# A change to a kernel

A Trainium2 kernel in raw Bass. Each change is traced through the code before it is run; then its result is given, and at the end why.

## The inputs

From the reference program:

~~~python
kernel_name = 'mk_seq_preln_d2_jaxref_r4_3c6320'
~~~

The reference program's inputs, by name, type and shape:

~~~text
L0_attn_x: float32 [16, 512, 256]
L0_attn_Wq: float32 [256, 256]
L0_attn_bq: float32 [256]
L0_attn_Wk: float32 [256, 256]
L0_attn_Wv: float32 [256, 256]
L0_attn_bv: float32 [256]
L0_attn_Wo: float32 [256, 256]
L0_attn_bo: float32 [256]
L0_ffn_w1_w: float32 [1024, 256]
L0_ffn_w1_s: float32 [1024]
L0_ffn_w2_w: float32 [1024, 256]
L0_ffn_w2_s: float32 [1024]
L0_ffn_h1_w: float32 [1024, 1024]
L0_ffn_h1_s: float32 [1024]
L0_ffn_h2_w: float32 [1024, 1024]
L0_ffn_h2_s: float32 [1024]
L0_ffn_w3_w: float32 [256, 1024]
L0_ffn_w3_s: float32 [256]
L1_attn_w_q: float32 [256, 256]
L1_attn_b_q: float32 [256]
L1_attn_w_k: float32 [256, 256]
L1_attn_b_k: float32 [256]
L1_attn_w_v: float32 [256, 256]
L1_attn_b_v: float32 [256]
L1_attn_w_out: float32 [256, 256]
L1_attn_b_out: float32 [256]
L1_ffn_weight: float32 [256, 256]
L1_ffn_aux_weight1: float32 [256, 256]
L1_ffn_aux_weight2: float32 [256, 256]
L1_ffn_bias: float32 [256]
~~~

## The kernel

This version passes the check below. Parts that the changes do not touch are left out, as marked.

~~~python
from contextlib import ExitStack
import numpy as np
import concourse.bass as bass
from concourse import mybir
F32 = mybir.dt.float32
F32R = mybir.dt.float32r
U16 = mybir.dt.uint16
I32 = mybir.dt.int32
ALU = mybir.AluOpType
ACT = mybir.ActivationFunctionType
AX = mybir.AxisListType
P = 128
D = 256
KD = D // P
HID = 1024
KH = HID // P
S = 512
NB = S // P
T = 16
HEAD = 16
HT = S // 2
HB = HT // P
PAIRS = KH // 2
SLOTS = 4
WHOLES = 2
RING = 4
EPS = 1e-5
LOOK = 2048
SQUARED = 768
STATS = {"ln_stats": 3, "ln_pow": 1}
ADDS = {
# ... lines 32 to 38 left out
    "AST": {**STATS, "a_tile": 1},
    "ANO": {"xn_ready": NB},
    "AB": {"bias_added": 1},
    "CST": STATS,
    "CNO": {"xn_ready": NB},
# ... lines 44 to 48 left out
    "AKV": {"att_fill": 1, "k_silu": 1, "phik_ready": 1},
    "AQ": {"att_fill": 2, "phiq_hi": 2, "phiq_ready": 2},
    "AS": {"att_fill": 1},
    "AM": {"att_fill": 1, "m_hi_ready": 1},
    "AO": {"att_fill": 2},
    "CV": {"att_fill": 2, "v_hi_ready": 2},
    "CZ": {"att_fill": 2, "z_hi_ready": 2},
# ... lines 56 to 58 left out
    "CF": {"att_fill": 4, "tanh_done": 4, "out_ready": 1},
    "SCALE": {},
    "PREP": {"split_hi": 2, "split_lo": 2},
    "WIDE": {},
    "FOLD0": {"att_fill": 3},
    "TAKE0": {"fold_hi": 2},
    "FOLD1": {"att_fill": 3},
    "TAKE1": {"fold_hi": 1},
    "LOOK": {"look_max": 1, "look_sum": 1},
    "CHECK": {"att_fill": 1},
}
NOT_SEMAPHORES = {"ffn_fill", "att_fill", "a_tile"}
def added(step):
    kind, number, _ = step
    return ADDS[f"{kind}{number}" if kind in ("FOLD", "TAKE") else kind]
def steps_from(plan):
    steps = []
    for word in plan.split():
        who, _, name = word.rpartition(":")
        kind = name.rstrip("0123456789")
        digits = name[len(kind):]
        steps.append((kind, int(digits) if digits else 0, who))
    return steps
PLAN = steps_from("""
    U0 c:CST U1 U2 U3 c:CNO G0 c:T c:CB c:CQ G1 c:CV c:CZ G2 c:CS0 G3 c:CP0 c:CS1 c:CS2 c:CO0 c:CP1 c:CS3
    H0 c:CO1 c:CP2 H1 c:CO2 BST1 c:CP3 BNO1 a:AST H2 c:CO3 c:DST H3 BT1 c:DNO W0 c:T a:ANO U0 U1 c:CF a:T
    U2 U3 a:AB a:AKV0 a:AKV1 a:AKV2 G0 a:AKV3 G1 G2 a:AS a:AQ a:AM G3 a:AO H0 H1 n:BST0 n:BNO0 H2 H3 n:BT0
    W1""")
def only(*whose):
    return [s for s in PLAN if s[2] in whose]
def with_checks(steps, behind):
    out, behind = [], dict(behind)
    for s in steps:
        out.append(s)
        out += steps_from(behind.pop(s[:2], ""))
    return out
CHECKED = ["w12", "h1", "h2", "w3"]
def total(steps):
    out = {}
    for s in steps:
        for name, n in added(s).items():
            out[name] = out.get(name, 0) + n
    return out
LOOKS = [2 * KD * HID // LOOK, KH * HID // LOOK, KH * HID // LOOK, KH * D // LOOK]
class Counts:
    def __init__(self, start, rate=None, it=None):
        self.now, self.rate, self.it = dict(start), rate or {}, it
        self.seen = {}
    def value(self, name, k=0):
        v = self.now.get(name, 0) + k
        r = self.rate.get(name, 0)
        return v if self.it is None or not r else self.it * r + v
    def bank(self, ring, k):
        v = self.now.get(ring, 0) + k
        n, r = v // RING + 1, self.rate.get(ring, 0) // RING
        return v % RING, (n if self.it is None or not r else self.it * r + n)
    def ago(self, ring, kind, j):
        return self.seen[kind, j].get(ring, 0) - self.now.get(ring, 0)
    def ahead(self, step):
        self.seen[step[:2]] = dict(self.now)
        for name, n in added(step).items():
            self.now[name] = self.now.get(name, 0) + n
STAGE_OF = {"AST": "A", "BST": "B", "CST": "C", "DST": "C"}
def before(value):
    return None if isinstance(value, int) and value <= 1 else value - 1
PROLOGUE = steps_from("""
    a:AST a:ANO a:AB PREP a:T a:AKV0 SCALE a:AKV1 a:AKV2 a:AKV3 a:AS a:AQ a:AM a:AO FOLD0 WIDE
    n:BST0 n:BNO0 TAKE0 n:BT0 FOLD1 LOOK00 TAKE1 LOOK01 CHECK0 LOOK10 LOOK11""")
FIRST = with_checks(only("", "a", "n"), {
    ("U", 1): "LOOK12", ("U", 2): "LOOK13", ("U", 3): "CHECK1", ("G", 0): "LOOK20", ("G", 1): "LOOK21 LOOK22",
    ("G", 2): "LOOK23", ("G", 3): "CHECK2 LOOK30", ("H", 0): "CHECK3"})
BODY = PLAN
LAST = only("", "c")
TAIL = only("c")
def build(nc, a):
    with ExitStack() as ctx:
        def sb(name, shape, dt=F32):
            return ctx.enter_context(nc.sbuf_tensor(name, shape, dt))
        def sem(name):
            return ctx.enter_context(nc.semaphore(name))
        banks = {r: [ctx.enter_context(nc.psum_tensor(f"{r}_{b}", [P, 512], F32)) for b in range(RING)]
                 for r in ("ffn_fill", "att_fill")}
        w12 = sb("w12", [P, 2, KD, HID], F32R)
        h1 = sb("h1", [P, KH, HID], F32R)
        h2 = sb("h2", [P, KH, HID], F32R)
        w3 = sb("w3", [P, KH, D], F32R)
        checked = [w12[:].rearrange("p a k n -> p (a k n)"), h1[:].rearrange("p k n -> p (k n)"),
                   h2[:].rearrange("p k n -> p (k n)"), w3[:].rearrange("p k n -> p (k n)")]
        def hi_lo(name, shape):
            return [sb(f"{name}_{part}", shape, F32R) for part in ("hi", "lo")]
        wq = hi_lo("wq", [P, KD, D])
        wkv = hi_lo("wkv", [P, KD, 2 * D])
        wo = sb("wo", [P, KD, D])
        wz = hi_lo("wz", [P, KD, D])
        wvo = hi_lo("wvo", [P, KD, D])
        wf = hi_lo("wf", [P, KD, D])
        scales = sb("scales", [P, 4, KH])
        cols = sb("cols", [P, 4, KD])
        scaled_bq = sb("scaled_bq", [P, KD])
        z_bias = sb("z_bias", [P, KD + 1])
        rows = sb("rows", [P, 6, D])
        bv_row, bo_row, s3_row, bout_row, fb_row, u_row = (rows[:, r, :] for r in range(6))
        ident = sb("ident", [P, P])
        ones = sb("ones", [P, P])
        head_mask = sb("head_mask", [P, P])
        x = sb("x", [P, SLOTS, NB, D])
        xn_b = sb("xn_b", [P, HB, D])
        half_hi = sb("half_hi", [P, KD, HT], F32R)
        half_lo = sb("half_lo", [P, KD, HT], F32R)
        act_hi = [sb(f"act{n}_hi", [P, KH, HT], F32R) for n in range(2)]
        act_lo = [sb(f"act{n}_lo", [P, KH, HT], F32R) for n in range(2)]
        gated = sb("gated", [P, 2, 2, HT])
        whole = sb("whole", [P, WHOLES, 2, HT])
        w_tmp = xn_b
        xn = sb("xn", [P, NB, D])
        silu_q = xn[:].rearrange("p (k b) d -> p k (b d)", k=KD)
        xt = hi_lo("xt", [P, KD, S])
        qz = hi_lo("qz", [P, KD, S])
        kv_b = sb("kv_b", [P, NB, D])
        m_parts = sb("m_parts", [P, 2, KD, D], F32R)
        m_sb = [m_parts[:, 0], m_parts[:, 1]]
        values = [sb("values_hi", [P, NB, D], F32R), m_parts[:].rearrange("p h k d -> p (h k) d")]
        prob = kv_b[:].rearrange("p (r a) d -> p r (a d)", r=2)
        prob_t = hi_lo("prob_t", [P, NB, P])
        kv = sb("kv", [P, KD, P])
        st = sb("st", [P, NB, 6])
        mv_of = {w: sb(f"mv_{w}", [P, NB, 2]) for w in "ABC"}
        var_eps_of = {w: sb(f"var_eps_{w}", [P, NB]) for w in "ABC"}
        rstd_of = {w: sb(f"rstd_{w}", [P, NB]) for w in "ABC"}
        minus_half = sb("minus_half", [P, NB])
        cq = sb("cq", [P, 2, NB])
        sm = sb("sm", [P, 5, NB])
        lowsum = sb("lowsum", [P, 4, 2 * max(LOOKS)])
        flag = sb("flag", [P, 5])
        raw_wkv = kv_b[:].rearrange("p (k a) d -> p k (a d)", k=KD)
        raw_wq = gated[:, 0]
        raw = [x[:, 1 + n // 2, 2 * (n % 2):2 * (n % 2) + 2, :] for n in range(6)]
        raw_q, raw_k, raw_v, raw_out, raw_f, raw_a1 = raw
        spare = whole[:].rearrange("p a b n -> p (a b n)")
        raw_a2 = spare[:, 0:512].rearrange("p (k n) -> p k n", k=KD)
        t1 = gated[:, 1]
        bk_wide = spare[:, 512:768].rearrange("p (k n) -> p k n", k=KD)
        bv_wide = spare[:, 768:1024].rearrange("p (k n) -> p k n", k=KD)
        squares = kv_b[:].rearrange("p a d -> p (a d)")
        full = {r: [sem(f"{r}_full{b}") for b in range(RING)] for r in banks}
        taken = {r: [sem(f"{r}_taken{b}") for b in range(RING)] for r in banks}
        names = sorted({n for increments in ADDS.values() for n in increments} - NOT_SEMAPHORES)
        s = {n: sem(n) for n in names}
        x_loaded, x_stored = sem("x_loaded"), sem("x_stored")
        a_loaded, c_loaded, small_loaded = sem("a_loaded"), sem("c_loaded"), sem("small_loaded")
        w_bounced = [sem(f"{n}_bounced") for n in CHECKED]
        w_loaded = [sem(f"{n}_loaded") for n in CHECKED]
        consts, wide, all_checked = sem("consts"), sem("wide"), sem("all_checked")
        start = {}
        phases = []
        for steps in (PROLOGUE, FIRST):
            phases.append(dict(start))
            for n, k in total(steps).items():
                start[n] = start.get(n, 0) + k
        phases.append(dict(start))
        rate = total(BODY)
        for n, k in rate.items():
            start[n] = start.get(n, 0) + k * (T - 2)
        phases.append(dict(start))
        for n, k in total(LAST).items():
            start[n] = start.get(n, 0) + k
        phases.append(dict(start))
        def steps_of(part, steps, counts, slots):
            for step in steps:
                part(step, counts, slots)
                counts.ahead(step)
        def walk_first(part):
            beginning = Counts(phases[0])
            steps_of(part, PROLOGUE, beginning, {"a": 0, "n": 0})
            steps_of(part, FIRST, beginning, {"": 0, "a": 1, "n": 1})
        def walk_rest(part):
            straight = Counts(phases[2])
            for it in range(T - 2):
                straight.seen = {}
                steps_of(part, BODY, straight, {"c": it % SLOTS, "": (it + 1) % SLOTS,
                                                "a": (it + 2) % SLOTS, "n": (it + 2) % SLOTS})
            straight.seen = {}
            steps_of(part, LAST, straight, {"c": (T - 2) % SLOTS, "": (T - 1) % SLOTS})
            straight.seen = {}
            steps_of(part, TAIL, straight, {"c": (T - 1) % SLOTS})
        def walk_rest_looped(eng, part):
            with nc.Fori(0, T - 2, engines=[eng.engine], hint_back_edge=True) as it:
                steps_of(part, BODY, Counts(phases[2], rate, it),
                         {"c": eng.snap(it % SLOTS), "": eng.snap((it + 1) % SLOTS),
                          "a": eng.snap((it + 2) % SLOTS), "n": eng.snap((it + 2) % SLOTS)})
            steps_of(part, LAST, Counts(phases[3]), {"c": (T - 2) % SLOTS, "": (T - 1) % SLOTS})
            steps_of(part, TAIL, Counts(phases[4]), {"c": (T - 1) % SLOTS})
        def walk(part):
            walk_first(part)
            walk_rest(part)
        def wait(eng, which, value):
            if value is not None and not (isinstance(value, int) and value <= 0):
                eng.wait_ge(which, value)
        def wait_apart(eng, which, value):
            if isinstance(value, int):
                eng.wait_ge(which, value)
            else:
                register = eng.to_reg(value)
                eng.wait_ge(consts, 7)
                eng.wait_ge(which, register)
        def to_fill(eng, c, ring, k):
            b, n = c.bank(ring, k)
            wait(eng, taken[ring][b], before(n))
            return banks[ring][b], full[ring][b]
        def filled(eng, c, ring, k):
            b, n = c.bank(ring, k)
            eng.wait_ge(full[ring][b], n)
            return banks[ring][b], taken[ring][b]
        def wait_taken(eng, c, ring, k):
            b, n = c.bank(ring, k)
            eng.wait_ge(taken[ring][b], n)
        two = lambda bank: bank[:].rearrange("p (a n) -> p a n", a=2)
        four = lambda bank: bank[:].rearrange("p (a n) -> p a n", a=4)
        def low_halves(j):
            halves = checked[j // 10].bitcast(U16).rearrange("p (n h) -> p n h", h=2)[:, :, 0]
            piece = halves[:, j % 10 * LOOK:(j % 10 + 1) * LOOK]
            return piece[:, :SQUARED], piece[:, SQUARED:]
        row2 = lambda row: row[:, None, :].broadcast_to([P, 2, D])
        block = ctx.enter_context(nc.Block())
        x_in = a["L0_attn_x"].rearrange("t (b p) d -> t p b d", p=P)
        x_out = a["out"].rearrange("t (b p) d -> t p b d", p=P)
        def km(name):
            return a[name].rearrange("(k p) n -> p k n", p=P)
        @block.sync
        def _(sp):
            sp.dma_start(x[:, 0], x_in[0]).then_inc(x_loaded, 16)
            sp.dma_start(raw_wkv[:, :, 0:D], km("wk0T")).then_inc(a_loaded, 16)
            sp.dma_start(raw_wkv[:, :, D:2 * D], km("wv0T")).then_inc(a_loaded, 16)
            sp.dma_start(raw_wq, km("wq0T")).then_inc(a_loaded, 16)
            sp.dma_start(wo[:], km("wo0T")).then_inc(a_loaded, 16)
            sp.dma_start(rows[:, 0:5, :], a["rows"][None].broadcast_to([P, 5, D])).then_inc(small_loaded, 16)
            sp.dma_start(cols[:], a["cols"]).then_inc(small_loaded, 16)
            sp.dma_start(scales[:], a["scales"]).then_inc(small_loaded, 16)
            parts = [[("w1T", w12[:, 0]), ("w2T", w12[:, 1])], [("h1T", h1[:])], [("h2T", h2[:])], [("w3T", w3[:])]]
            def bounce(layer):
                for name, _ in parts[layer]:
                    sp.dma_start(a["scratch_" + name], a[name]).then_inc(w_bounced[layer], 16)
            def land(layer):
                sp.wait_ge(w_bounced[layer], 16 * len(parts[layer]))
                for name, tile in parts[layer]:
                    sp.dma_start(tile.bitcast(F32), a["scratch_" + name].rearrange("(k p) n -> p k n", p=P))\
                      .then_inc(w_loaded[layer], 16)
            for tile, name in ((raw_q, "L1_attn_w_q"), (raw_k, "L1_attn_w_k"), (raw_v, "L1_attn_w_v"),
                               (raw_out, "woutT"), (raw_f, "wfT"), (raw_a1, "L1_ffn_aux_weight1"),
                               (raw_a2, "L1_ffn_aux_weight2")):
                sp.dma_start(tile, km(name)).then_inc(c_loaded, 16)
            bounce(0)
            bounce(1)
            land(0)
            land(1)
            bounce(2)
            land(2)
            bounce(3)
            land(3)
            c = Counts(phases[0])
            for step in PROLOGUE:
                if step[:2] == ("FOLD", 1):
                    wait_taken(sp, c, "att_fill", 2)
                c.ahead(step)
            for t in range(1, SLOTS):
                sp.dma_start(x[:, t], x_in[t]).then_inc(x_loaded, 16)
                sp.wait_ge(x_loaded, 16 * (t + 1))
            for t in range(T - SLOTS):
                sp.wait_ge(s["out_ready"], t + 1)
                sp.dma_start(x_out[t], x[:, t % SLOTS]).then_inc(x_stored, 16)
                sp.wait_ge(x_stored, 16 * t + 16)
                sp.wait_ge(x_loaded, 16 * t + 16 * SLOTS)
                sp.dma_start(x[:, t % SLOTS], x_in[t + SLOTS]).then_inc(x_loaded, 16)
            for t in range(T - SLOTS, T):
                sp.wait_ge(s["out_ready"], t + 1)
                sp.dma_start(x_out[t], x[:, t % SLOTS]).then_inc(x_stored, 16)
            sp.wait_ge(x_stored, 16 * T)
        @block.gpsimd
        def _(pool):
            pool.memset(ident[:], 0.0).then_inc(consts, 1)
            pool.memset(head_mask[:], 1.0).then_inc(consts, 1)
            pool.memset(ones[:], 1.0).then_inc(consts, 1)
            pool.memset(minus_half[:], -0.5).then_inc(consts, 1)
            pool.wait_ge(consts, 4)
            pool.affine_select(out=ident[:], in_=ident[:], compare_op=ALU.not_equal, fill=1.0, base=0,
                               pattern=[[-1, P]], channel_multiplier=1).then_inc(consts, 1)
            hm = head_mask[:].rearrange("p (g r) -> p g r", r=HEAD)
            pool.affine_select(out=hm, in_=hm, compare_op=ALU.is_ge, fill=0.0, base=0,
                               pattern=[[-HEAD, P // HEAD], [0, HEAD]], channel_multiplier=1).then_inc(consts, 1)
            pool.wait_ge(consts, 6)
            pool.affine_select(out=hm, in_=hm, compare_op=ALU.is_ge, fill=0.0, base=HEAD - 1,
                               pattern=[[HEAD, P // HEAD], [0, HEAD]], channel_multiplier=-1).then_inc(consts, 1)
            def add_bias(c, xs, bias_row):
                pool.wait_ge(small_loaded, 16 * 3)
                wait_apart(pool, s["xn_ready"], c.value("xn_ready"))
                for b in range(0, NB, 2):
                    last = pool.tensor_tensor(xs[:, b:b + 2, :], xs[:, b:b + 2, :], row2(bias_row), ALU.add)
                last.then_inc(s["bias_added"], 1)
            def inverse_deviation(c, stage, nb):
                wait_apart(pool, s["ln_stats"], c.value("ln_stats", 3))
                pool.tensor_tensor(rstd_of[stage][:, :nb], var_eps_of[stage][:, :nb], minus_half[:, :nb], ALU.pow)\
                    .then_inc(s["ln_pow"], 1)
            def part(step, c, slots):
                kind, j, who = step
                if kind in STAGE_OF:
                    inverse_deviation(c, STAGE_OF[kind], HB if kind == "BST" else NB)
                elif kind in ("AB", "CB"):
                    add_bias(c, x[:, slots[who]], bo_row if kind == "AB" else bout_row)
                elif kind == "U":
                    n = c.now.get("ffn_ready", 0)
                    pool.wait_ge(s["hi_ready"], c.value("hi_ready", 1))
                    blocks = slice(2 * j, 2 * j + 2)
                    pool.tensor_tensor(act_lo[0][:, blocks], whole[:, n % WHOLES], act_hi[0][:, blocks].bitcast(F32),
                                       ALU.subtract).then_inc(s["ffn_ready"], 1)
                elif kind == "CF":
                    for b in range(NB):
                        wait_apart(pool, s["tanh_done"], c.value("tanh_done", b + 1))
                        xb = x[:, slots[who], b, :]
                        last = pool.tensor_tensor(xb, xb, kv_b[:, b, :], ALU.add)
                    last.then_inc(s["out_ready"], 1)
            walk(part)
        @block.vector
        def _(dve):
            def statistics(c, xs, stage, nb):
                mv = mv_of[stage]
                for b in range(nb):
                    last = dve.bn_stats(st[:, b, :], xs[:, b, :])
                last.then_inc(s["ln_stats"], 1)
                wait_apart(dve, s["ln_stats"], c.value("ln_stats", 1))
                for b in range(nb):
                    last = dve.bn_aggr(mv[:, b, :], st[:, b, :])
                last.then_inc(s["ln_stats"], 1)
                dve.wait_ge(s["ln_stats"], c.value("ln_stats", 2))
                dve.tensor_scalar(var_eps_of[stage][:, :nb], mv[:, :nb, 1], EPS, None, ALU.add)\
                   .then_inc(s["ln_stats"], 1)
            def normalise(c, xs, out, stage, nb):
                dve.wait_ge(s["ln_pow"], c.value("ln_pow"))
                for b in range(nb):
                    dve.tensor_scalar(out[:, b, :], xs[:, b, :], mv_of[stage][:, b, 0:1],
                                      rstd_of[stage][:, b:b + 1], ALU.subtract, ALU.mult).then_inc(s["xn_ready"], 1)
            def part(step, c, slots):
                kind, j, who = step
                if kind == "AST":
                    wait_apart(dve, x_loaded, c.value("a_tile", 1) * 16)
                    statistics(c, x[:, slots[who]], "A", NB)
                elif kind == "CST":
                    wait_apart(dve, s["b_done"], c.value("b_done"))
                    statistics(c, x[:, slots[who]], "C", NB)
                elif kind in ("ANO", "CNO", "DNO"):
                    normalise(c, x[:, slots[who]], xn, "A" if kind == "ANO" else "C", NB)
                elif kind == "CQ":
                    dve.wait_ge(s["xn_ready"], c.value("xn_ready"))
                    for b in range(NB):
                        last = dve.tensor_tensor_reduce(kv_b[:, b, :], xn[:, b, :], u_row, 1.0, 0.0,
                                                        ALU.mult, ALU.add, cq[:, 0, b:b + 1])
                    last.then_inc(s["key_bias"], 1)
# ... lines 415 to 421 left out
                elif kind == "BST":
                    xs = x[:, slots[who]]
                    if j == 0:
                        b, n = c.bank("att_fill", c.ago("att_fill", "AO", 0) + 1)
                        wait_apart(dve, taken["att_fill"][b], n)
                    statistics(c, xs[:, HB * j:HB * j + HB], "B", HB)
# ... lines 428 to 439 left out
                elif kind == "U":
# ... lines 441 to 444 left out
                    for o in range(2):
                        last = dve.scalar_tensor_tensor(whole[:, n % WHOLES, o, :], two(bank)[:, o, :],
                                                        scales[:, 1, 2 * j + o:2 * j + o + 1],
                                                        gated[:, j % 2, o, :], ALU.mult, ALU.mult)
                    last.then_inc(out, 1)
                    wait_taken(dve, c, "ffn_fill", 1)
                    dve.tensor_copy(act_hi[0][:, 2 * j:2 * j + 2], whole[:, n % WHOLES]).then_inc(s["hi_ready"], 1)
                elif kind in ("G", "H"):
                    n, dst, blocks = c.now.get("ffn_ready", 0), 1 if kind == "G" else 0, slice(2 * j, 2 * j + 2)
                    wait_taken(dve, c, "ffn_fill", 0)
                    dve.tensor_copy(act_hi[dst][:, blocks], whole[:, n % WHOLES]).then_inc(s["hi_ready"], 1)
                    dve.wait_ge(s["hi_ready"], c.value("hi_ready", 1))
                    dve.tensor_tensor(act_lo[dst][:, blocks], whole[:, n % WHOLES], act_hi[dst][:, blocks].bitcast(F32),
# ... lines 458 to 464 left out
                elif kind == "AKV":
# ... lines 466 to 470 left out
                    bank, out = filled(dve, c, "att_fill", 0)
                    dve.tensor_tensor(kv_b[:, j, :], bank[:, D:2 * D], bv_row, ALU.add).then_inc(out, 1)
                    dve.tensor_scalar(xn[:, j, :], xn[:, j, :], 1.0, None, ALU.add).then_inc(s["phik_ready"], 1)
                elif kind == "AQ":
# ... lines 475 to 535 left out
                elif kind == "CF":
                    for b in range(NB):
                        bank, out = filled(dve, c, "att_fill", b)
                        dve.tensor_tensor(kv_b[:, b, :], bank[:, 0:D], fb_row, ALU.add).then_inc(out, 1)
                elif kind == "PREP":
                    for n, (whole_w, parts_w) in enumerate(((raw_wkv, wkv), (raw_wq, wq))):
                        dve.wait_ge(s["split_hi"], n + 1)
                        dve.tensor_tensor(parts_w[1][:], whole_w, parts_w[0][:].bitcast(F32), ALU.subtract)\
                           .then_inc(s["split_lo"], 1)
                elif kind == "WIDE":
                    for k in range(KD):
                        dve.tensor_scalar(bk_wide[:, k, :], ones[:], cols[:, 2, k:k + 1], None, ALU.mult)\
                           .then_inc(wide, 1)
                        dve.tensor_scalar(bv_wide[:, k, :], ones[:], cols[:, 3, k:k + 1], None, ALU.mult)\
                           .then_inc(wide, 1)
                elif kind == "TAKE":
                    first = c.ago("att_fill", "FOLD", j)
                    def take_split(k, dst, nth):
                        bank, out = filled(dve, c, "att_fill", first + k)
                        dve.tensor_copy(dst[0][:], two(bank)).then_inc(s["fold_hi"], 1)
                        dve.wait_ge(s["fold_hi"], nth)
                        dve.tensor_tensor(dst[1][:], two(bank), dst[0][:].bitcast(F32), ALU.subtract).then_inc(out, 1)
                    if j == 0:
                        bank, out = filled(dve, c, "att_fill", first)
                        dve.tensor_copy(t1, two(bank)).then_inc(out, 1)
                        take_split(1, wz, 1)
                        take_split(2, wvo, 2)
                    else:
                        bank, out = filled(dve, c, "att_fill", first)
                        dve.tensor_copy(z_bias[:], bank[:, 0:KD + 1]).then_inc(out, 1)
                        bank, out = filled(dve, c, "att_fill", first + 1)
                        dve.tensor_copy(u_row, two(bank)[:, 1, :])
                        dve.tensor_tensor(bout_row, two(bank)[:, 0, :], bout_row, ALU.add).then_inc(out, 1)
                        take_split(2, wf, 3)
                elif kind == "LOOK":
                    dve.wait_ge(w_loaded[j // 10], 16 * (2 if j < 10 else 1))
                    dve.tensor_reduce(lowsum[:, j // 10, 2 * (j % 10):2 * (j % 10) + 1], low_halves(j)[1],
                                      AX.X, ALU.max).then_inc(s["look_max"], 1)
                elif kind == "CHECK":
                    bank, out = filled(dve, c, "att_fill", 0)
                    dve.tensor_reduce(flag[:, j:j + 1], bank[:, 0:2 * LOOKS[j]], AX.X, ALU.add).then_inc(out, 1)
                    if j == len(CHECKED) - 1:
                        wait_taken(dve, c, "att_fill", 0)
                        dve.tensor_reduce(flag[:, 4:5], flag[:, 0:4], AX.X, ALU.add).then_inc(all_checked, 1)
            walk(part)
        @block.scalar
        def _(act):
            def part(step, c, slots):
                kind, j, who = step
                if kind == "T":
                    for k in range(KD):
# ... lines 587 to 591 left out
                elif kind == "U":
# ... lines 593 to 595 left out
                    for o in range(2):
                        last = act.activation(gated[:, j % 2, o, :], two(bank)[:, o, :], ACT.Silu,
                                              scale=scales[:, 0, 2 * j + o:2 * j + o + 1])
                    last.then_inc(out, 1)
                elif kind in ("G", "H"):
                    n = c.now.get("ffn_ready", 0)
                    act.wait_ge(s["ffn_ready"], c.value("ffn_ready", 1 - WHOLES))
                    bank, out = filled(act, c, "ffn_fill", 0)
                    layer = 2 if kind == "G" else 3
                    for o in range(2):
                        last = act.activation(whole[:, n % WHOLES, o, :], two(bank)[:, o, :], ACT.Gelu,
                                              scale=scales[:, layer, 2 * j + o:2 * j + o + 1])
                    last.then_inc(out, 1)
                elif kind == "AKV":
                    bank, _ = filled(act, c, "att_fill", 0)
                    act.activation(xn[:, j, :], bank[:, 0:D], ACT.Silu, scale=HEAD ** -0.25)\
                       .then_inc(s["k_silu"], 1)
                elif kind == "AQ":
                    act.wait_ge(wide, 1)
                    for k in range(KD):
# ... lines 616 to 618 left out
                elif kind == "CV":
                    for g in range(2):
                        bank, _ = filled(act, c, "att_fill", g)
                        act.activation(values[0][:, 2 * g:2 * g + 2, :], two(bank), ACT.Copy)\
                           .then_inc(s["v_hi_ready"], 1)
                elif kind == "AM":
                    bank, _ = filled(act, c, "att_fill", 0)
                    act.activation(m_sb[0], two(bank), ACT.Copy).then_inc(s["m_hi_ready"], 1)
# ... lines 627 to 633 left out
                    act.wait_ge(s["exp_bias"], c.value("exp_bias", 1))
                    q = slice(j, j + 1)
                    act.activation(prob[:, j % 2, :], bank[:], ACT.Exp, bias=sm[:, 2, q], scale=float(D) ** -0.5,
                                   accum_out=sm[:, 3, q]).then_inc(out, 1)
                elif kind == "CP":
                    bank, _ = filled(act, c, "att_fill", 0)
                    act.activation(prob_t[0][:], four(bank), ACT.Copy).then_inc(s["prob_hi_ready"], 1)
                elif kind == "CF":
                    for b in range(NB):
                        wait_taken(act, c, "att_fill", b)
                        act.activation(kv_b[:, b, :], kv_b[:, b, :], ACT.Tanh).then_inc(s["tanh_done"], 1)
                elif kind == "LOOK":
                    act.wait_ge(w_loaded[j // 10], 16 * (2 if j < 10 else 1))
                    wait(act, s["look_sum"], c.value("look_sum"))
                    act.activation(squares[:, :SQUARED], low_halves(j)[0], ACT.Square,
                                   accum_out=lowsum[:, j // 10, 2 * (j % 10) + 1:2 * (j % 10) + 2])\
                       .then_inc(s["look_sum"], 1)
                elif kind == "PREP":
                    act.wait_ge(a_loaded, 16 * 4)
                    act.activation(wkv[0][:], raw_wkv, ACT.Copy).then_inc(s["split_hi"], 1)
                    act.activation(wq[0][:], raw_wq, ACT.Copy).then_inc(s["split_hi"], 1)
            walk(part)
        @block.tensor
        def _(pe):
            flags = {}
            plain = {"form": None}
            def product(out, pairs):
                for n, (lhsT, rhs) in enumerate(pairs):
                    last = pe.matmul(out, lhsT, rhs, start=n == 0, stop=n == len(pairs) - 1)
                return last
            def pairs3(lhsT, rhs):
                return [(lhsT[0], rhs[0]), (lhsT[0], rhs[1]), (lhsT[1], rhs[0])]
            def product3(out, blocks):
                return product(out, [pair for lhsT, rhs in blocks for pair in pairs3(lhsT, rhs)])
            def of(parts, *index):
                return [part[(slice(None), *index)] for part in parts]
            def ffn_products(c, layer, emit):
                if plain["form"] is not None:
                    emit(plain["form"])
                    return
                if layer not in flags:
                    wait_taken(pe, c, "att_fill", c.ago("att_fill", "CHECK", layer))
                    flags[layer] = pe.value_load(flag[0:1, layer:layer + 1].bitcast(I32))
                with pe.If(flags[layer] != 0):
                    emit(lambda ap: ap.bitcast(F32))
                with pe.Else():
                    emit(lambda ap: ap)
            def hidden(c, layer, weights, src, j):
                bank, done = to_fill(pe, c, "ffn_fill", 0)
                def emit(view):
                    for k in range(KH):
                        if j == 0 and k % 2 == 0:
                            pe.wait_ge(s["ffn_ready"], c.value("ffn_ready", k // 2 + 1 - PAIRS))
                        for o in range(2):
                            w = weights[:, k, (2 * j + o) * P:(2 * j + o + 1) * P]
                            for half, moving in enumerate((act_hi[src], act_lo[src])):
                                last = pe.matmul(two(bank)[:, o, :], view(w), view(moving[:, k, :]),
                                                 start=k == 0 and o == 0 and half == 0,
                                                 stop=k == KH - 1 and half == 1, skip_group_check=True)
                    last.then_inc(done, 1)
                ffn_products(c, layer, emit)
            def part(step, c, slots):
                kind, j, who = step
                if kind == "T":
# ... lines 698 to 713 left out
                elif kind == "U":
                    if j == 0:
                        wait_taken(pe, c, "ffn_fill", -1 if c.it is None and c.now["ffn_fill"] == 1 else -2)
                    a_bank, a_done = to_fill(pe, c, "ffn_fill", 0)
                    b_bank, b_done = to_fill(pe, c, "ffn_fill", 1)
                    def emit(view):
                        for which, (bank, done) in enumerate(((a_bank, a_done), (b_bank, b_done))):
                            for o in range(2):
                                cols_o = slice((2 * j + o) * P, (2 * j + o + 1) * P)
                                last = product(two(bank)[:, o, :],
                                               [(view(w12[:, which, k, cols_o]), view(moving[:, k, :]))
                                                for k in range(KD) for moving in (half_hi, half_lo)])
                            last.then_inc(done, 1)
# ... lines 727 to 733 left out
                    def emit(view):
                        for k in range(KH):
                            if k % 2 == 0:
                                pe.wait_ge(s["ffn_ready"], c.value("ffn_ready", k // 2 + 1 - PAIRS))
                            for b in range(HB):
                                for half, part_of in enumerate((act_hi[0], act_lo[0])):
                                    last = pe.matmul(two(bank)[:, b, :], view(part_of[:, k, b * P:(b + 1) * P]),
                                                     view(w3[:, k, :]), start=k == 0 and b == 0 and half == 0,
                                                     stop=k == KH - 1 and half == 1, skip_group_check=True)
                        last.then_inc(done, 1)
# ... lines 744 to 770 left out
                elif kind == "AM":
                    wait_taken(pe, c, "att_fill", c.ago("att_fill", "AS", 0))
                    bank, done = to_fill(pe, c, "att_fill", 0)
                    for g in range(KD):
                        last = product(two(bank)[:, g, :], [(kv[:, g, :], wo[:, g, :])])
                    last.then_inc(done, 1)
                elif kind == "AO":
                    wait_taken(pe, c, "att_fill", c.ago("att_fill", "AM", 0))
                    pe.wait_ge(s["phiq_ready"], c.value("phiq_ready"))
                    for g in range(2):
# ... lines 781 to 858 left out
                elif kind == "CHECK":
                    pe.wait_ge(s["look_max"], c.value("look_max"))
                    pe.wait_ge(s["look_sum"], c.value("look_sum"))
                    bank, done = to_fill(pe, c, "att_fill", 0)
                    product(bank[:, 0:2 * LOOKS[j]], [(ones[:], lowsum[:, j, 0:2 * LOOKS[j]])]).then_inc(done, 1)
            pe.wait_ge(consts, 7)
            walk_first(part)
# ... lines 866 to 873 left out
def kernel(**inputs):
    import concourse.bacc as bacc
    from concourse.bass_utils import run_bass_kernel_spmd
    def t(name):
        return np.ascontiguousarray(np.asarray(inputs[name]).T)
    def columns(*names):
        return np.ascontiguousarray(np.stack([np.asarray(inputs[name]).reshape(-1, P).T for name in names], axis=1))
# ... lines 881 to 894 left out
    for name, array in given.items():
        arrays["in_" + name] = array
        args[name] = nc.dram_tensor("in_" + name, array.shape, F32, kind="ExternalInput").ap()
    for name in ("w1T", "w2T", "h1T", "h2T", "w3T"):
        args["scratch_" + name] = nc.dram_tensor("scratch_" + name, given[name].shape, F32, kind="Internal").ap()
    args["out"] = nc.dram_tensor("out_0", (T, S, D), F32, kind="ExternalOutput").ap()
# ... lines 901 to 904 left out
~~~

## The check

Each version is built for the chip and then run in the instruction-level simulator with its race detector on. The run must end, and the outputs must be finite and agree with the reference within bounds. A version can fail by a data race, a semaphore race, a deadlock, NaN or inf, wrong values, a read of memory that it has not written, or a refusal by the build. The simulator fills memory that was never written with NaN and refuses most reads of bytes that still belong to an earlier tile.

## Change 1, to the kernel above

~~~diff
--- before.py
+++ after.py
@@ -86,12 +86,6 @@
     W1""")
 def only(*whose):
     return [s for s in PLAN if s[2] in whose]
-def with_checks(steps, behind):
-    out, behind = [], dict(behind)
-    for s in steps:
-        out.append(s)
-        out += steps_from(behind.pop(s[:2], ""))
-    return out
 CHECKED = ["w12", "h1", "h2", "w3"]
 def total(steps):
     out = {}
@@ -122,11 +116,12 @@
 def before(value):
     return None if isinstance(value, int) and value <= 1 else value - 1
 PROLOGUE = steps_from("""
-    a:AST a:ANO a:AB PREP a:T a:AKV0 SCALE a:AKV1 a:AKV2 a:AKV3 a:AS a:AQ a:AM a:AO FOLD0 WIDE
-    n:BST0 n:BNO0 TAKE0 n:BT0 FOLD1 LOOK00 TAKE1 LOOK01 CHECK0 LOOK10 LOOK11""")
-FIRST = with_checks(only("", "a", "n"), {
-    ("U", 1): "LOOK12", ("U", 2): "LOOK13", ("U", 3): "CHECK1", ("G", 0): "LOOK20", ("G", 1): "LOOK21 LOOK22",
-    ("G", 2): "LOOK23", ("G", 3): "CHECK2 LOOK30", ("H", 0): "CHECK3"})
+    a:AST a:ANO a:AB PREP a:T a:AKV0 SCALE a:AKV1 a:AKV2 a:AKV3 a:AS a:AQ a:AM LOOK00 a:AO
+    n:BST0 LOOK01 n:BNO0 n:BT0 CHECK0""")
+FIRST = steps_from("""
+    U0 a:AST U1 a:ANO U2 a:T U3 LOOK10 a:AB a:AKV0 a:AKV1 LOOK11 a:AKV2 LOOK12 a:AKV3 LOOK13 CHECK1 a:AS a:AQ
+    G0 a:AM FOLD0 G1 TAKE0 a:AO WIDE G2 LOOK20 LOOK21 FOLD1 TAKE1 G3 LOOK22 LOOK23 CHECK2 LOOK30
+    H0 CHECK3 H1 BST1 BNO1 H2 H3 BT1 W0 U0 U1 U2 U3 G0 G1 G2 G3 H0 H1 n:BST0 n:BNO0 H2 H3 n:BT0 W1""")
 BODY = PLAN
 LAST = only("", "c")
 TAIL = only("c")
@@ -165,7 +160,10 @@
         xn_b = sb("xn_b", [P, HB, D])
         half_hi = sb("half_hi", [P, KD, HT], F32R)
         half_lo = sb("half_lo", [P, KD, HT], F32R)
-        act_hi = [sb(f"act{n}_hi", [P, KH, HT], F32R) for n in range(2)]
+        act0_hi = sb("act0_hi", [P, KH, HT], F32R)
+        squares_at = nc.sbuf_base
+        act_hi = [act0_hi, sb("act1_hi", [P, KH, HT], F32R)]
+        early_squares = nc.alloc_sbuf_tensor_at("early_squares", [P, SQUARED], F32, offset=squares_at)
         act_lo = [sb(f"act{n}_lo", [P, KH, HT], F32R) for n in range(2)]
         gated = sb("gated", [P, 2, 2, HT])
         whole = sb("whole", [P, WHOLES, 2, HT])
@@ -177,9 +175,12 @@
         kv_b = sb("kv_b", [P, NB, D])
         m_parts = sb("m_parts", [P, 2, KD, D], F32R)
         m_sb = [m_parts[:, 0], m_parts[:, 1]]
-        values = [sb("values_hi", [P, NB, D], F32R), m_parts[:].rearrange("p h k d -> p (h k) d")]
+        staged_at = nc.sbuf_base
+        staged = sb("staged", [P, 4, KD, D])
+        values = [nc.alloc_sbuf_tensor_at("values_hi", [P, NB, D], F32R, offset=staged_at), m_parts[:].rearrange("p h k d -> p (h k) d")]
         prob = kv_b[:].rearrange("p (r a) d -> p r (a d)", r=2)
-        prob_t = hi_lo("prob_t", [P, NB, P])
+        prob_t = [nc.alloc_sbuf_tensor_at(f"prob_t_{part}", [P, NB, P], F32R, offset=staged_at + 4 * P * NB * n)
+                  for n, part in ((2, "hi"), (3, "lo"))]
         kv = sb("kv", [P, KD, P])
         st = sb("st", [P, NB, 6])
         mv_of = {w: sb(f"mv_{w}", [P, NB, 2]) for w in "ABC"}
@@ -192,22 +193,18 @@
         flag = sb("flag", [P, 5])
         raw_wkv = kv_b[:].rearrange("p (k a) d -> p k (a d)", k=KD)
         raw_wq = gated[:, 0]
-        raw = [x[:, 1 + n // 2, 2 * (n % 2):2 * (n % 2) + 2, :] for n in range(6)]
-        raw_q, raw_k, raw_v, raw_out, raw_f, raw_a1 = raw
-        spare = whole[:].rearrange("p a b n -> p (a b n)")
-        raw_a2 = spare[:, 0:512].rearrange("p (k n) -> p k n", k=KD)
-        t1 = gated[:, 1]
-        bk_wide = spare[:, 512:768].rearrange("p (k n) -> p k n", k=KD)
-        bv_wide = spare[:, 768:1024].rearrange("p (k n) -> p k n", k=KD)
-        squares = kv_b[:].rearrange("p a d -> p (a d)")
+        raw_q, raw_k, raw_v, raw_out = (x[:, 2 + n // 2, 2 * (n % 2):2 * (n % 2) + 2, :] for n in range(4))
+        raw_f, raw_a1, raw_a2, t1 = (staged[:, n] for n in range(4))
+        bk_wide, bv_wide = (raw_a1[:, n].rearrange("p (k n) -> p k n", k=KD) for n in range(KD))
+        late_squares = kv_b[:].rearrange("p a d -> p (a d)")
         full = {r: [sem(f"{r}_full{b}") for b in range(RING)] for r in banks}
         taken = {r: [sem(f"{r}_taken{b}") for b in range(RING)] for r in banks}
         names = sorted({n for increments in ADDS.values() for n in increments} - NOT_SEMAPHORES)
         s = {n: sem(n) for n in names}
-        x_loaded, x_stored = sem("x_loaded"), sem("x_stored")
+        x_loaded, x_stored = [sem(f"x_loaded{n}") for n in range(SLOTS)], sem("x_stored")
         a_loaded, c_loaded, small_loaded = sem("a_loaded"), sem("c_loaded"), sem("small_loaded")
         w_bounced = [sem(f"{n}_bounced") for n in CHECKED]
-        w_loaded = [sem(f"{n}_loaded") for n in CHECKED]
+        w_loaded = [[sem(f"{n}_loaded{half}") for half in range(2)] for n in CHECKED]
         consts, wide, all_checked = sem("consts"), sem("wide"), sem("all_checked")
         start = {}
         phases = []
@@ -274,6 +271,8 @@
             eng.wait_ge(taken[ring][b], n)
         two = lambda bank: bank[:].rearrange("p (a n) -> p a n", a=2)
         four = lambda bank: bank[:].rearrange("p (a n) -> p a n", a=4)
+        def landed(j):
+            return w_loaded[j // 10][j % 10 * 2 // LOOKS[j // 10]]
         def low_halves(j):
             halves = checked[j // 10].bitcast(U16).rearrange("p (n h) -> p n h", h=2)[:, :, 0]
             piece = halves[:, j % 10 * LOOK:(j % 10 + 1) * LOOK]
@@ -286,7 +285,7 @@
             return a[name].rearrange("(k p) n -> p k n", p=P)
         @block.sync
         def _(sp):
-            sp.dma_start(x[:, 0], x_in[0]).then_inc(x_loaded, 16)
+            sp.dma_start(x[:, 0], x_in[0]).then_inc(x_loaded[0], 16)
             sp.dma_start(raw_wkv[:, :, 0:D], km("wk0T")).then_inc(a_loaded, 16)
             sp.dma_start(raw_wkv[:, :, D:2 * D], km("wv0T")).then_inc(a_loaded, 16)
             sp.dma_start(raw_wq, km("wq0T")).then_inc(a_loaded, 16)
@@ -294,41 +293,48 @@
             sp.dma_start(rows[:, 0:5, :], a["rows"][None].broadcast_to([P, 5, D])).then_inc(small_loaded, 16)
             sp.dma_start(cols[:], a["cols"]).then_inc(small_loaded, 16)
             sp.dma_start(scales[:], a["scales"]).then_inc(small_loaded, 16)
-            parts = [[("w1T", w12[:, 0]), ("w2T", w12[:, 1])], [("h1T", h1[:])], [("h2T", h2[:])], [("w3T", w3[:])]]
-            def bounce(layer):
-                for name, _ in parts[layer]:
+            def bounce(layer, *names):
+                for name in names:
                     sp.dma_start(a["scratch_" + name], a[name]).then_inc(w_bounced[layer], 16)
-            def land(layer):
-                sp.wait_ge(w_bounced[layer], 16 * len(parts[layer]))
-                for name, tile in parts[layer]:
-                    sp.dma_start(tile.bitcast(F32), a["scratch_" + name].rearrange("(k p) n -> p k n", p=P))\
-                      .then_inc(w_loaded[layer], 16)
-            for tile, name in ((raw_q, "L1_attn_w_q"), (raw_k, "L1_attn_w_k"), (raw_v, "L1_attn_w_v"),
-                               (raw_out, "woutT"), (raw_f, "wfT"), (raw_a1, "L1_ffn_aux_weight1"),
+            def land(layer, half, name, tile):
+                k = tile.shape[1]
+                sp.dma_start(tile.bitcast(F32), a["scratch_" + name].rearrange("(k p) n -> p k n", p=P)[:, :k]
+                             if half == 0 else
+                             a["scratch_" + name].rearrange("(k p) n -> p k n", p=P)[:, -k:])\
+                  .then_inc(w_loaded[layer][half], 16)
+            bounce(0, "w1T", "w2T")
+            sp.dma_start(x[:, 1], x_in[1]).then_inc(x_loaded[1], 16)
+            for tile, name in ((raw_f, "wfT"), (raw_a1, "L1_ffn_aux_weight1"), (raw_q, "L1_attn_w_q"),
+                               (raw_k, "L1_attn_w_k"), (raw_v, "L1_attn_w_v"), (raw_out, "woutT"),
                                (raw_a2, "L1_ffn_aux_weight2")):
                 sp.dma_start(tile, km(name)).then_inc(c_loaded, 16)
-            bounce(0)
-            bounce(1)
-            land(0)
-            land(1)
-            bounce(2)
-            land(2)
-            bounce(3)
-            land(3)
+            sp.wait_ge(w_bounced[0], 16 * 2)
+            land(0, 0, "w1T", w12[:, 0])
+            land(0, 1, "w2T", w12[:, 1])
+            bounce(1, "h1T")
+            bounce(3, "w3T")
+            sp.wait_ge(w_bounced[1], 16)
+            land(1, 0, "h1T", h1[:, :KH // 2])
+            land(1, 1, "h1T", h1[:, KH // 2:])
+            bounce(2, "h2T")
+            sp.wait_ge(w_bounced[3], 16)
+            land(3, 0, "w3T", w3[:])
+            sp.wait_ge(w_bounced[2], 16)
+            land(2, 0, "h2T", h2[:, :KH // 2])
+            land(2, 1, "h2T", h2[:, KH // 2:])
             c = Counts(phases[0])
-            for step in PROLOGUE:
+            for step in PROLOGUE + FIRST:
                 if step[:2] == ("FOLD", 1):
-                    wait_taken(sp, c, "att_fill", 2)
+                    wait_taken(sp, c, "att_fill", 0)
+                    wait_taken(sp, c, "att_fill", 1)
                 c.ahead(step)
-            for t in range(1, SLOTS):
-                sp.dma_start(x[:, t], x_in[t]).then_inc(x_loaded, 16)
-                sp.wait_ge(x_loaded, 16 * (t + 1))
+            for t in range(2, SLOTS):
+                sp.dma_start(x[:, t], x_in[t]).then_inc(x_loaded[t], 16)
             for t in range(T - SLOTS):
                 sp.wait_ge(s["out_ready"], t + 1)
                 sp.dma_start(x_out[t], x[:, t % SLOTS]).then_inc(x_stored, 16)
                 sp.wait_ge(x_stored, 16 * t + 16)
-                sp.wait_ge(x_loaded, 16 * t + 16 * SLOTS)
-                sp.dma_start(x[:, t % SLOTS], x_in[t + SLOTS]).then_inc(x_loaded, 16)
+                sp.dma_start(x[:, t % SLOTS], x_in[t + SLOTS]).then_inc(x_loaded[t % SLOTS], 16)
             for t in range(T - SLOTS, T):
                 sp.wait_ge(s["out_ready"], t + 1)
                 sp.dma_start(x_out[t], x[:, t % SLOTS]).then_inc(x_stored, 16)
@@ -399,7 +405,8 @@
             def part(step, c, slots):
                 kind, j, who = step
                 if kind == "AST":
-                    wait_apart(dve, x_loaded, c.value("a_tile", 1) * 16)
+                    n = c.value("a_tile")
+                    dve.wait_ge(x_loaded[n % SLOTS], 16 * (n // SLOTS + 1))
                     statistics(c, x[:, slots[who]], "A", NB)
                 elif kind == "CST":
                     wait_apart(dve, s["b_done"], c.value("b_done"))
@@ -568,7 +575,7 @@
                         dve.tensor_tensor(bout_row, two(bank)[:, 0, :], bout_row, ALU.add).then_inc(out, 1)
                         take_split(2, wf, 3)
                 elif kind == "LOOK":
-                    dve.wait_ge(w_loaded[j // 10], 16 * (2 if j < 10 else 1))
+                    dve.wait_ge(landed(j), 16)
                     dve.tensor_reduce(lowsum[:, j // 10, 2 * (j % 10):2 * (j % 10) + 1], low_halves(j)[1],
                                       AX.X, ALU.max).then_inc(s["look_max"], 1)
                 elif kind == "CHECK":
@@ -643,9 +650,9 @@
                         wait_taken(act, c, "att_fill", b)
                         act.activation(kv_b[:, b, :], kv_b[:, b, :], ACT.Tanh).then_inc(s["tanh_done"], 1)
                 elif kind == "LOOK":
-                    act.wait_ge(w_loaded[j // 10], 16 * (2 if j < 10 else 1))
+                    act.wait_ge(landed(j), 16)
                     wait(act, s["look_sum"], c.value("look_sum"))
-                    act.activation(squares[:, :SQUARED], low_halves(j)[0], ACT.Square,
+                    act.activation(early_squares[:] if j < 20 else late_squares[:, :SQUARED], low_halves(j)[0], ACT.Square,
                                    accum_out=lowsum[:, j // 10, 2 * (j % 10) + 1:2 * (j % 10) + 2])\
                        .then_inc(s["look_sum"], 1)
                 elif kind == "PREP":
~~~

### Trace

1. Hunks in order.
 - `with_checks` is removed.
 - `PROLOGUE` and `FIRST` are rewritten. FOLD, TAKE and WIDE move into `FIRST`, and tile 1's `a:` steps move beside tile 0's U and G steps.
 - `early_squares` is placed at the address where `act1_hi` starts.
 - `staged` takes the place of `values_hi` and `prob_t`, which become views by address.
 - `raw_q/k/v/out` go to x slots 2 and 3. `raw_f`, `raw_a1`, `raw_a2` and `t1` go to `staged`. `bk_wide` and `bv_wide` go over `raw_a1`.
 - `x_loaded` becomes four semaphores, and `w_loaded` two per layer. `landed(j)` is added.
 - The sync queue's order of loads and its FOLD1 wait change.
 - AST and LOOK waits change.
 - The LOOK square target splits at j = 20.

2. Do any removed names still have printed users? `with_checks` served only `FIRST`. `squares` was used only in the LOOK activation, which now picks one of the two new names. `spare` and `raw` have no other printed user. The FOLD lines are left out (tensor part), so their exact operands are not visible.

3. `landed(j)`: `LOOKS` is [2, 4, 4, 1]. Layer 0: j=0 gives 0, j=1 gives 1*2//2 = 1. Layer 1: 10 and 11 give 0, 12 and 13 give 1. Layer 3: 30 gives 0. Each LOOK piece is 2048 of the flat elements. `w12[:, 0]` holds 2*1024 = 2048, one piece; half of `h1` holds 4*1024 = 4096, two pieces. The whole of `w3` is 8*256 = 2048, one piece. Pieces and halves match, and every used half is waited for at 16.

4. `land`: for `w12[:, 1]`, k = 2, half 1 takes `[:, -2:]` of two blocks, which is all of them. For `h1[:, KH // 2:]`, k = 4 and `-4:` is blocks 4 to 7. `w3` uses half 0 with k = 8. Shapes agree. Each land follows a full wait on its own bounce semaphore: 32 for layer 0, 16 for the others. This is the completion wait that the Trainium skill (DMA: Bandwidth & Descriptors) demands between dependent DMAs.

5. Does the tensor engine read weights before both halves land? It waits for CHECK through `c.ago("att_fill", "CHECK", layer)`. CHECK waits `look_max` and `look_sum` over all pieces. CHECK0 precedes U0, CHECK1 precedes G0, CHECK2 precedes H0 and CHECK3 precedes W0. Every first use is covered.

6. x semaphores. DVE uses `walk`, so `n` is a plain integer: 0 in `PROLOGUE`, 1 in `FIRST`, then 2 to 15. Tile 0 waits `x_loaded[0]` at 16, tile 1 `x_loaded[1]` at 16, tile 4 `x_loaded[0]` at 32, tile 15 `x_loaded[3]` at 64. The refill of slot 0 is issued after `out_ready` 1 and after `x_stored` 16, so tile 0's AST long since consumed the first 16. No two loads in flight share a semaphore, which makes the removed sync-queue waits unnecessary.

7. Slot 1 is loaded at once. Could raw weights share it? They now occupy x[:, 2] and x[:, 3] only (`2 + n // 2`, n = 0 to 3). Slots 2 and 3 are reloaded after FOLD1's fills 0 and 1 are taken. TAKE1 takes `z_bias`, then `u_row` and `bout_row`, then `wf`. Only the third could still be running. Its product, by its name and by `t1` being kept from FOLD0, belongs to `wfT` with the two aux weights, all in `staged`; the lines that would confirm it are left out. Nothing printed shows it touching slots 2 or 3.

8. WIDE writes over `raw_a1`. In `FIRST` it follows TAKE0 on DVE, and TAKE0 waits on all three FOLD0 banks, so FOLD0's reads are finished. Whether FOLD1 reads `raw_a1` again is in a left-out line; loading `raw_f` and `raw_a1` first and `raw_a2` last suggests `t1` is made from the first two.

9. Does AQ on the scalar engine hang on `act.wait_ge(wide, 1)`, with WIDE now further behind? In the old `PROLOGUE` WIDE also came after AQ, AM and AO on DVE, so that wait must be met by something unprinted, SCALE being the candidate. SCALE keeps its place before AQ.

10. `staged` bytes: 4*2*256*4 = 8192. `values_hi` takes 0 to 4095, `prob_t` hi 4096 to 6143, lo 6144 to 8191, since 4*128*4 = 2048 times 2 and 3. Writers CV and CP belong to `c:` steps, first met in `BODY`. They wait on banks filled by the tensor engine after FOLD1 in its program order, and the Trainium skill (TensorE: Matmul & The Clock Gate) says matmuls complete in that order. FOLD reads precede the overwrite. The space sum is unchanged.

11. `early_squares`: 3072 bytes over `act1_hi`, 8192 bytes. LOOK00 to LOOK13 write it. The first `act1_hi` write is G0 on DVE. DVE runs CHECK1 first, which waits a bank that the tensor engine fills only after `look_sum` covers LOOK13. Successive squares wait `look_sum` on their own engine. Ordered.

12. `late_squares` lies over `kv_b`, where tile 1's AKV leaves values for AS. Could LOOK20 overwrite them while AS reads? The scalar engine passes AM first: `filled(act, c, "att_fill", 0)`. AM's matmuls follow AS's on the tensor queue, so AS's reads are done. Afterwards CQ's write to `kv_b` on DVE comes after CHECK3, whose fill waited LOOK30. Closed both ways. Moving layers 0 and 1 off `kv_b` is what lets LOOK11 to LOOK13 sit among tile 1's AKV steps.

13. Ring trips in `FIRST`: AM takes one bank, FOLD0 the next three, AO two. AO's first bank was AM's, and its second was FOLD0's first, which TAKE0 releases. DVE order is AM, G1, TAKE0, AO; the tensor order is AM, FOLD0, G1, AO. No wait points to a later step. FOLD1 then needs banks whose takes are all earlier. TAKE0's `ago` is -3. The lookups use `seen`, not fixed distances.

14. The fixed distance in U0: `-1 if ... c.now["ffn_fill"] == 1 else -2`. At the first U0 only BT0 appears to have filled (its count is left out), as in the former order. At the second, `BT1 W0 U0` keeps BT1 at -2. At the end, `n:BT0 W1` keeps BT0 at -2 for `BODY`.

15. BST0 in `FIRST` uses AO's second bank at a computed count, met long before. `st`, `mv_A` and `var_eps_A` are reused for tile 1 after tile 0's `ln_pow` and ANO, on the same DVE order with `ln_stats` waits. `u_row` and `bout_row` are set by TAKE1 before any `c:` step.

16. Forecast: no fault survives in the printed lines. The riskiest new access is LOOK20's write to `kv_b`, closed by the scalar engine's AM wait `filled(act, c, "att_fill", 0)`. What remains open are the unseen FOLD operands, on which the overlay of `raw_a1` and the early reload of slots 2 and 3 depend. A pass is expected.

Verdict before the run: it passes the check (chance of passing: 80 in 100).

### Result

The version passed the check.

## Why change 1 passed

A near version failed with a semaphore race:

~~~text
SemaphoreRace: SP (I-66) increments semaphore 144:x_loaded from 16 to 32 and is not ordered after DVE (I-851)'s wait for it >= 16, which can be met by SP (I-56) (incremented it to 16) and also by this update: on hardware the wait may pass after either.
~~~

From that version to this one:

~~~diff
--- before.py
+++ after.py
@@ -202,5 +202,5 @@
         names = sorted({n for increments in ADDS.values() for n in increments} - NOT_SEMAPHORES)
         s = {n: sem(n) for n in names}
-        x_loaded, x_stored = sem("x_loaded"), sem("x_stored")
+        x_loaded, x_stored = [sem(f"x_loaded{n}") for n in range(SLOTS)], sem("x_stored")
         a_loaded, c_loaded, small_loaded = sem("a_loaded"), sem("c_loaded"), sem("small_loaded")
         w_bounced = [sem(f"{n}_bounced") for n in CHECKED]
@@ -286,5 +286,5 @@
         @block.sync
         def _(sp):
-            sp.dma_start(x[:, 0], x_in[0]).then_inc(x_loaded, 16)
+            sp.dma_start(x[:, 0], x_in[0]).then_inc(x_loaded[0], 16)
             sp.dma_start(raw_wkv[:, :, 0:D], km("wk0T")).then_inc(a_loaded, 16)
             sp.dma_start(raw_wkv[:, :, D:2 * D], km("wv0T")).then_inc(a_loaded, 16)
@@ -304,5 +304,5 @@
                   .then_inc(w_loaded[layer][half], 16)
             bounce(0, "w1T", "w2T")
-            sp.dma_start(x[:, 1], x_in[1]).then_inc(x_loaded, 16)
+            sp.dma_start(x[:, 1], x_in[1]).then_inc(x_loaded[1], 16)
             for tile, name in ((raw_f, "wfT"), (raw_a1, "L1_ffn_aux_weight1"), (raw_q, "L1_attn_w_q"),
                                (raw_k, "L1_attn_w_k"), (raw_v, "L1_attn_w_v"), (raw_out, "woutT"),
@@ -330,12 +330,10 @@
                 c.ahead(step)
             for t in range(2, SLOTS):
-                sp.dma_start(x[:, t], x_in[t]).then_inc(x_loaded, 16)
-                sp.wait_ge(x_loaded, 16 * (t + 1))
+                sp.dma_start(x[:, t], x_in[t]).then_inc(x_loaded[t], 16)
             for t in range(T - SLOTS):
                 sp.wait_ge(s["out_ready"], t + 1)
                 sp.dma_start(x_out[t], x[:, t % SLOTS]).then_inc(x_stored, 16)
                 sp.wait_ge(x_stored, 16 * t + 16)
-                sp.wait_ge(x_loaded, 16 * t + 16 * SLOTS)
-                sp.dma_start(x[:, t % SLOTS], x_in[t + SLOTS]).then_inc(x_loaded, 16)
+                sp.dma_start(x[:, t % SLOTS], x_in[t + SLOTS]).then_inc(x_loaded[t % SLOTS], 16)
             for t in range(T - SLOTS, T):
                 sp.wait_ge(s["out_ready"], t + 1)
@@ -408,5 +406,6 @@
                 kind, j, who = step
                 if kind == "AST":
-                    wait_apart(dve, x_loaded, c.value("a_tile", 1) * 16)
+                    n = c.value("a_tile")
+                    dve.wait_ge(x_loaded[n % SLOTS], 16 * (n // SLOTS + 1))
                     statistics(c, x[:, slots[who]], "A", NB)
                 elif kind == "CST":
~~~

The place most easily broken is the load of tile 1, which the change issues beside tile 0's load: `sp.dma_start(x[:, 1], x_in[1])` now stands near the head of the sync queue, before any wait for tile 0. What keeps it right is one semaphore per slot, `x_loaded = [sem(f"x_loaded{n}") ...]`, with DVE waiting on `x_loaded[n % SLOTS]` for `16 * (n // SLOTS + 1)`.

In the near version both loads add 16 to one `x_loaded`. The message says that SP's increment from 16 to 32 is not ordered after DVE's wait for 16 and that either load may meet that wait; counting SP's DMAs from I-56, the load of x[:, 0], the load of x[:, 1] is the tenth after it, I-66, and the only DVE wait for 16 is tile 0's AST. The Trainium skill (DMA: Bandwidth & Descriptors) gives the rule too: two DMAs in flight on one semaphore can fill each other's count.

The kernel before the change also had one `x_loaded`, but there tile 1's load came after `wait_taken(sp, c, "att_fill", 2)` at FOLD1, later than tile 0's statistics, and each later load was issued only after a wait for the load before it. With four semaphores, a slot's second load is issued only after `out_ready` and `x_stored` for its previous tile, so no two increments compete.

On a chip. No chip run of this version is shown, and a pass in the simulator leaves that open.

The trace in hindsight. The forecast was right. Step 6 decided it: per-slot semaphores, values 16, 16, 32 and 64 for tiles 0, 1, 4 and 15, recount correctly. Step 13's orders agree with `FIRST`, which reads `G0 a:AM FOLD0 G1 TAKE0 a:AO`; its DVE order leaves out FOLD0, for which no DVE part is printed. Steps 7 and 8 rested on left-out FOLD operands, step 9 on SCALE, and step 14 on BT's unseen fill count. The pass settles those doubts for the simulator's run only.

To carry over. When a change lets a second DMA start that is ordered neither after a wait that counts only the first nor after the first's completion, check that the two do not increment the same semaphore, if there is such a wait; count, per slot, which loads can be in flight at each wait.
